# Rebalancing the ViT layer kernel across engines: weight low-part splits to GpSimd, row normalisation and the `gws` copy to ScalarE, and a reordered tile schedule

A Trainium2 kernel in raw Bass, reviewed for correctness before it was run.

## The reference

~~~python
import numpy as np
import jax
import jax.numpy as jnp
def _softmax(x, axis=-1):
    return jax.nn.softmax(x, axis=axis)
def _gelu(x):
    return jax.nn.gelu(x, approximate=True)
def _silu(x):
    return jax.nn.silu(x)
def _sigmoid(x):
    return jax.nn.sigmoid(x)
def _layernorm(x, axis=-1, eps=1e-05):
    m = jnp.mean(x, axis=axis, keepdims=True)
    v = jnp.var(x, axis=axis, keepdims=True)
    return (x - m) / jnp.sqrt(v + eps)
def _scatter_add(tgt, idx, src, axis=0):
    return tgt.at[idx].add(src)
def _segment_sum(src, seg, n):
    return jax.ops.segment_sum(src, seg, n)
kernel_name = 'mk_vit_tower_d1_tok_img768_r4_7cfedf'
def setup_inputs(seed: int=0):
    np.random.seed(seed)
    _w = jnp.asarray
    def _rec_inputs():
        import jax
        import jax.numpy as jnp
        _rk = jax.random.key(seed)
        x = -0.000147625 + 0.999875 * jax.random.normal(jax.random.fold_in(_rk, 1), (64, 12, 224, 224), jnp.float32)
        return x
    x = _rec_inputs()
    def _L0_tok_setup():
        import jax, jax.numpy as jnp
        import numpy as np
        IMG = 224
        PATCH = 16
        EMBED = 192
        C = 12
        B = 64
        key = jax.random.key(seed)
        k1, k2 = jax.random.split(key)
        x = jax.random.normal(k1, (B, C, IMG, IMG), dtype=jnp.float32)
        channel_weights = jax.random.normal(k2, (C, EMBED), dtype=jnp.float32)
        return {'x': x, 'channel_weights': channel_weights}
    _L0_tok_all = _L0_tok_setup()
    _L0_tok_in = {k: v for k, v in _L0_tok_all.items() if k in ('channel_weights',)}
    del _L0_tok_all
    def _L0_attn_setup():
        import jax, jax.numpy as jnp
        import numpy as np
        import math
        DIM = 192
        NUM_HEADS = 12
        HEAD_DIM = DIM // NUM_HEADS
        ORDER = 2
        SCALE = HEAD_DIM ** (-0.5)
        key = jax.random.key(seed)
        ks = jax.random.split(key, 5)
        B, N, C = (8, 256, DIM)
        x = jax.random.normal(ks[0], (B, N, C), dtype=jnp.float32)
        w_qkv = jax.random.normal(ks[1], (C, 3 * C), dtype=jnp.float32) * C ** (-0.5)
        w_proj = jax.random.normal(ks[2], (C, C), dtype=jnp.float32) * C ** (-0.5)
        b_proj = jax.random.normal(ks[3], (C,), dtype=jnp.float32) * 0.02
        return {'x': x, 'w_qkv': w_qkv, 'w_proj': w_proj, 'b_proj': b_proj}
    _L0_attn_all = _L0_attn_setup()
    _L0_attn_in = {k: v for k, v in _L0_attn_all.items() if k in ('w_qkv', 'w_proj', 'b_proj')}
    del _L0_attn_all
    def _L0_ffn_setup():
        import jax, jax.numpy as jnp
        import numpy as np
        E, C, F, K = (8, 192, 768, 2)
        key = jax.random.key(seed)
        k0, k1, k2, k3 = jax.random.split(key, 4)
        B, T = (8, 512)
        return {'x': jax.random.normal(k0, (B, T, C), jnp.float32), 'router_w': jax.random.normal(k1, (E, C), jnp.float32) * 0.02, 'w1': jax.random.normal(k2, (E, C, F), jnp.float32) * 0.02, 'b1': jnp.zeros((E, F), jnp.float32), 'w2': jax.random.normal(k3, (E, F, C), jnp.float32) * 0.02, 'b2': jnp.zeros((E, C), jnp.float32)}
    _L0_ffn_all = _L0_ffn_setup()
    _L0_ffn_in = {k: v for k, v in _L0_ffn_all.items() if k in ('router_w', 'w1', 'b1', 'w2', 'b2')}
    del _L0_ffn_all
    return {'x': x, 'L0_tok_channel_weights': _L0_tok_in['channel_weights'], 'L0_attn_w_qkv': _L0_attn_in['w_qkv'], 'L0_attn_w_proj': _L0_attn_in['w_proj'], 'L0_attn_b_proj': _L0_attn_in['b_proj'], 'L0_ffn_router_w': _L0_ffn_in['router_w'], 'L0_ffn_w1': _L0_ffn_in['w1'], 'L0_ffn_b1': _L0_ffn_in['b1'], 'L0_ffn_w2': _L0_ffn_in['w2'], 'L0_ffn_b2': _L0_ffn_in['b2']}
def reference(x, L0_tok_channel_weights, L0_attn_w_qkv, L0_attn_w_proj, L0_attn_b_proj, L0_ffn_router_w, L0_ffn_w1, L0_ffn_b1, L0_ffn_w2, L0_ffn_b2):
    import jax
    import jax.numpy as jnp
    def _L0_tok_ref(x, channel_weights):
        import jax, jax.numpy as jnp
        import numpy as np
        IMG = 224
        PATCH = 16
        EMBED = 192
        C = 12
        B = 64
        Bb, Cc, H, W = x.shape
        K = PATCH
        n = H // K
        pooled = x.reshape(Bb, Cc, n, K, n, K).sum(axis=(3, 5))
        out = jnp.einsum('bcij,ce->bije', pooled, channel_weights)
        return out.reshape(Bb, n * n, EMBED)
    def _L0_attn_ref(x, w_qkv, w_proj, b_proj):
        import jax, jax.numpy as jnp
        import numpy as np
        import math
        DIM = 192
        NUM_HEADS = 12
        HEAD_DIM = DIM // NUM_HEADS
        ORDER = 2
        SCALE = HEAD_DIM ** (-0.5)
        B, N, C = x.shape
        H, Dh = (NUM_HEADS, HEAD_DIM)
        qkv = (x @ w_qkv).reshape(B, N, 3, H, Dh)
        qkv = jnp.transpose(qkv, (2, 0, 3, 1, 4))
        q, k, v = (qkv[0], qkv[1], qkv[2])
        q = q * SCALE
        qk = jnp.einsum('bhnd,bhmd->bhnm', q, k)
        attn = jnp.ones_like(qk)
        x_power = qk
        for i in range(1, ORDER + 1):
            attn = attn + x_power / math.factorial(i)
            if i < ORDER:
                x_power = x_power * qk
        attn = jax.nn.relu(attn)
        attn = attn / jnp.sum(attn, axis=-1, keepdims=True)
        out = jnp.einsum('bhnm,bhmd->bhnd', attn, v)
        out = jnp.transpose(out, (0, 2, 1, 3)).reshape(B, N, C)
        return out @ w_proj + b_proj
    def _L0_ffn_ref(x, router_w, w1, b1, w2, b2):
        import jax, jax.numpy as jnp
        import numpy as np
        E, C, F, K = (8, 192, 768, 2)
        B, T, Cc = x.shape
        flat = x.reshape(-1, Cc)
        logits = flat @ router_w.T
        probs = jax.nn.softmax(logits.astype(jnp.float32), axis=-1)
        top_w, top_i = jax.lax.top_k(probs, K)
        top_w = (top_w / top_w.sum(-1, keepdims=True)).astype(x.dtype)
        out = jnp.zeros_like(flat)
        for e in range(E):
            w_e = jnp.sum(top_w * (top_i == e), axis=-1)[:, None]
            h = jax.nn.gelu(flat @ w1[e] + b1[e], approximate=False)
            out = out + w_e * (h @ w2[e] + b2[e])
        return out.reshape(B, T, Cc)
    h = _L0_tok_ref(x, L0_tok_channel_weights)
    h = h + _L0_attn_ref(_layernorm(h, axis=-1), L0_attn_w_qkv, L0_attn_w_proj, L0_attn_b_proj)
    h = h + _L0_ffn_ref(_layernorm(h, axis=-1), L0_ffn_router_w, L0_ffn_w1, L0_ffn_b1, L0_ffn_w2, L0_ffn_b2)
    return h
_drawn_inputs = setup_inputs
def setup_inputs(seed=0):
    import zlib
    import numpy as np
    out = dict(_drawn_inputs(seed))
    spreads = {'L0_ffn_b1': (0.0, 0.8), 'L0_ffn_b2': (0.0, 2.0)}
    factors = {'L0_attn_w_qkv': 8.0,
     'L0_attn_w_proj': 8.0,
     'L0_attn_b_proj': 172.344,
     'L0_ffn_router_w': 8.0,
     'L0_ffn_w1': 8.0,
     'L0_ffn_w2': 8.0}
    for name, (base, spread) in spreads.items():
        noise = np.random.default_rng([zlib.crc32(name.encode()), seed]).standard_normal(out[name].shape)
        drawn = base * np.exp(spread * noise) if base else spread * noise
        out[name] = jnp.asarray(drawn.astype(out[name].dtype))
    for name, factor in factors.items():
        out[name] = (out[name] * factor).astype(out[name].dtype)
    return out
~~~

## The kernel before

This version passed the check below.

Parts that the change does not touch are left out, as marked.

~~~python
from contextlib import ExitStack
import numpy as np
import concourse.bass as bass
from concourse import mybir
ALU = mybir.AluOpType
ACT = mybir.ActivationFunctionType
F32 = mybir.dt.float32
F32R = mybir.dt.float32r
BF16 = mybir.dt.bfloat16
I32 = mybir.dt.int32
U32 = mybir.dt.uint32
AX = mybir.AxisListType
B, C, IMG, PATCH = 64, 12, 224, 16
G = IMG // PATCH
NTOK = G * G
E = 192
HEADS, HD = 12, 16
NE, FF = 8, 768
EPS = 1e-5
IPS = 4
STEPS = B // IPS
TOK = NTOK // 2
NT = 2 * IPS
ROWP = IMG // 2
U = C + 1
NF = U * (U + 1) // 2
FOFF = [sum(U - a for a in range(i)) for i in range(U)]
HV = HD + 1
NV = HEADS * HV
ATT = E + U
KA = (ATT + 1) // 2
KB = ATT - KA
RES = E + NE
ROW = E + NE + 1
T = 512
TP = T // 128
MC = FF // 128
KH = E // 2
KB1 = E - 128
TOKENS = B * NTOK
CAP = TOKENS + T
IDLE = NE * CAP
CHUNKS = 2 * IPS
XSLOTS = 4
CH = C // 2
TILES_PER_STEP = 3
PRO = 4
TILES = 57
TAIL = (TILES - (STEPS - PRO) * TILES_PER_STEP) // TILES_PER_STEP
# ... lines 50 to 53 left out
_C = {}
_W = 0
# ... lines 56 to 61 left out
CONSTS = _W
def constants():
    c = np.zeros((128, CONSTS), np.float32)
    def put(name, a, rows):
        o, w = _C[name]
        c[:rows, o:o + w] = np.asarray(a, np.float32).reshape(rows, w)
# ... lines 68 to 71 left out
    put("spread", np.tile(np.eye(C), (1, IPS)), C)
# ... lines 73 to 93 left out
    put("iota", np.tile(np.arange(NE), (128, 1)), 128)
    put("base", np.tile(np.arange(NE) * CAP, (128, 1)), 128)
    t = np.arange(NT)
    put("ids", (t % IPS) * NTOK + (t // IPS) * TOK + np.arange(TOK)[:, None], TOK)
    put("tri", np.arange(TOK)[:, None] < np.where(np.arange(128) < TOK, np.arange(128), 0), TOK)
    pad = np.arange(TOKENS, TOKENS + T, dtype=np.int32).reshape(128, TP)
    return c, pad
STEP_ALONE = """S1 S2 P P P P P P P P S3 P P S4 P P P P P S5 S6 P P P S7 P P P P P P S8 P P P P P P P R
                P P P P P P P P P P P P P P P P P S9 Q0 Q1 Q2 Q3""".split()
ORDER = [
    """M0 S1 M1 Z1 K P S2 P M2 P N0 P M3 W0 P X0 N1 L P P M4 P X1 P N2 P M5 S3 W1 J P P N3 P Z0 S4 P P P""".split(),
    """M0 <N4 P M1 <N5 <Y <A S5 Z1 K P M2 P N0 P M3 S6 W0 P X0 N1 P L P M4 P X1 S7 N2 P P M5 W1 J P P N3 P P Z0 S8 P P""".split(),
    """M0 <N4 P M1 <N5 <Y <A R Z1 K P M2 S9 P N0 Q0 P M3 W0 P X0 N1 P Q1 L M4 P X1 P N2 P Q2 M5 W1 J P N3 P P Z0 P P
       Q3 N4 P N5 Y A P""".split(),
]
PARTS = IPS * C
assert STEP_ALONE.count("P") == sum(o.count("P") for o in ORDER) == PARTS
def vit_layer(nc, x, cw, w_qkv, w_proj, b_proj, router, w1, b1, w2, b2, consts, padids, out):
    rows_d = nc.dram_tensor("rows_d", [IDLE + T, ROW], F32, kind="Internal").ap()
    b2_d = nc.dram_tensor("b2_d", [NE, 3, E], BF16, kind="Internal").ap()
    with ExitStack() as ctx:
        def sb(name, shape, dt=F32):
            return ctx.enter_context(nc.sbuf_tensor(name, shape, dt))
        def sem(name):
            return ctx.enter_context(nc.semaphore(name))
        ps = ctx.enter_context(nc.psum_tensor("ps", [128, 8, 512], F32))
# ... lines 120 to 152 left out
        phiT = sb("phiT", [NF, NT * TOK])
        gws = sb("gws", [NF, IPS, NV])
        us = sb("us", [NF, HEADS, IPS, HV])
        rden = sb("rden", [TOK, 2, HEADS])
        att = sb("att", [TOK, NT, ATT])
        attA = sb("attA", [KA, NT * TOK])
        attB = sb("attB", [KB, NT * TOK])
        h1s = sb("h1s", [TOK, NT, RES])
        stats = sb("stats", [TOK, NT, 6])
        mv = sb("mv", [TOK, NT, 2])
        var2 = sb("var2", [TOK, NT])
        rstd2 = sb("rstd2", [TOK, NT])
        top = sb("top", [TOK, NT, NE])
        topi = sb("topi", [TOK, NT, NE], U32)
        gap = sb("gap", [TOK, NT])
        th = sb("th", [TOK, NT])
        idxf = sb("idxf", [TOK, 2, NT])
        hot = sb("hot", [TOK, 2 * NT, NE])
        hotw = sb("hotw", [TOK, 2 * NT, NE])
        gk = sb("gk", [TOK, 2, NT])
        mask = sb("mask", [TOK, (NT + 1) * NE], BF16)
        ids = sb("ids", [TOK, NT])
# ... lines 175 to 177 left out
        sloti = sb("sloti", [TOK, 2 * NT], I32)
        rows = sb("rows", [TOK, NT, ROW])
        endi = sb("endi", [1, NE], I32)
        cons = sb("cons", [128, NE])
# ... lines 182 to 189 left out
        xr = sb("xr", [128, 3, TP, ROW])
        w1r = sb("w1r", [128, 2, FF])
        w1h = sb("w1h", [128, 2, FF], F32R)
        w1l = sb("w1l", [128, 2, FF], F32R)
        w2r = sb("w2r", [128, MC, E])
        w2h = sb("w2h", [128, MC, E], F32R)
        w2l = sb("w2l", [128, MC, E], F32R)
# ... lines 197 to 208 left out
        wqkv = w1r[0:KH].rearrange("p a f -> p (a f)")[:, 0:2 * 3 * E].rearrange("p (a f) -> p a f", a=2)
        def const(name, rows=128):
            o, w = _C[name]
            return cst[0:rows, o:o + w]
# ... lines 213 to 217 left out
        SETUP = {
            "pool": ["zeros", "fills", "pad"],
            "dve": ["copies", "cwc", "router", "cwT", "rtT", "gram", "wide", "mix", "amat"]
                   + [f"score{h}" for h in range(HEADS)] + ["score", "b2"],
# ... lines 222 to 238 left out
        s_phi = sem("phi_ready")
        s_g, s_phT = sem("moments_ready"), sem("phiT_turned")
        s_gts, s_phTs = sem("moments_copied"), sem("phiT_copied")
        s_gw, s_gws = sem("gw_ready"), sem("gw_copied")
        s_u, s_us = sem("u_ready"), sem("u_copied")
        s_num, s_att = sem("num_ready"), sem("att_ready")
        s_turn, s_tA, s_tB = sem("att_turned"), sem("attT_by_act"), sem("attT_by_dve")
        s_res, s_h1 = sem("residual_ready"), sem("residual_copied")
        s_stored = sem("residual_stored")
        s_gap, s_th = sem("gap_ready"), sem("tanh_ready")
        s_mask, s_rank = sem("mask_ready"), sem("rank_ready")
        s_slots = sem("slots_ready")
        s_listed = sem("rows_listed")
        s_pick = sem("tile_picked")
        s_free = sem("tile_buffers_free")
        s_xt, s_xa, s_xd = sem("rows_turned"), sem("xT_by_act"), sem("xT_by_dve")
        s_w1h, s_w1l = sem("w1_high_ready"), sem("w1_low_ready")
        s_w2h, s_w2l = sem("w2_high_ready"), sem("w2_low_ready")
        s_h, s_hT, s_hl = sem("hidden_ready"), sem("hidden_gelu"), sem("hidden_low_ready")
        s_n, s_y, s_ys = sem("chunk_added"), sem("y_ready"), sem("y_scaled")
# ... lines 259 to 262 left out
        NUMB, TURN, RESB = (1, 2, 0, 1), (2, 0, 1, 2), (0, 1, 2, 0)
        HB, XB = (3, 4, 5, 3, 5, 4), (4, 3)
# ... lines 265 to 269 left out
            return (j - buf) * 16 + 48
        wv3 = const("wvinit", U).rearrange("p (h v) -> p h v", h=HEADS)
        xv = x.rearrange("b c (p r) w -> b p c (r w)", r=2)
        outv = out[0:TOKENS].rearrange("(b h p) e -> b p h e", h=2, p=TOK)
        def tiles_do(eng, handlers, s=None, j=None, with_tiles=True, with_step=True, pooling=True):
            part = 0
            for b, names in enumerate(ORDER if with_tiles else [STEP_ALONE]):
                for name in names:
                    before = name[0] == "<"
                    if name[before] in "LJZKMWXNYA":
                        if with_tiles and name[before] in handlers:
                            handlers[name[before]](j + b - before, b - before,
                                                   *([int(name[before + 1:])] if name[before + 1:] else []))
                    elif name[0] == "P":
                        if with_step and pooling and "P" in handlers:
                            handlers["P"](s, part)
                        part += 1
                    elif with_step:
                        if name[0] == "Q":
                            if "Q" in handlers:
                                handlers["Q"](s, int(name[1:]))
                        elif name in handlers:
                            handlers[name](s)
        def schedule(eng, handlers, start=None, prime=None, before_tail=None):
            with eng.Fori(0, PRO) as s:
                if start:
                    start(s)
                tiles_do(eng, handlers, s=s, with_tiles=False)
            if prime:
                prime()
            with eng.Fori(PRO, STEPS - 1) as s:
                if start:
# ... lines 302 to 314 left out
        def _(sp):
# ... lines 316 to 333 left out
            for k in range(XSLOTS, CHUNKS):
                sp.wait_ge(s_pooled, CH * (k - XSLOTS + 1))
                load_chunk(0, k)
            set_wait(sp, "pool", "pad")
            sp.dma_start(rows_d[IDLE:IDLE + T].rearrange("(p n) c -> p n c", n=TP), pad[:]).then_inc(d_pad, 16)
            sp.dma_start(out[TOKENS:TOKENS + T].rearrange("(p n) c -> p n c", n=TP),
# ... lines 340 to 351 left out
            def load_rows(j, buf, listed):
# ... lines 353 to 355 left out
                sp.wait_ge(s_free, j + 1)
                sp.wait_ge(s_listed, listed)
                w = d_rows[buf]
                sp.dma_start(xr[:, buf], rows_d[bass.ds(row, T)]
# ... lines 360 to 364 left out
            def load_w1(j, buf, first=False):
                e = sp.value_load(seli[0:1, buf, 0:1], min_val=0, max_val=NE - 1)
                if not first:
                    sp.wait_ge(s_w1l, 2 * j)
                for dst, src in ((w1r[:, 0], w1[bass.ds(e, 1), 0:128]), (w1r[0:KB1, 1], w1[bass.ds(e, 1), 128:E]),
                                 (w1r[KB1:128, 1], w1[bass.ds(e, 1), 128:E])):
                    sp.dma_start(dst, src.rearrange("b p f -> p (b f)")).then_inc(d_w1, 16)
            def load_w2(j, buf, first=False):
                e = sp.value_load(seli[0:1, buf, 0:1], min_val=0, max_val=NE - 1)
                if not first:
                    sp.wait_ge(s_w2l, 2 * j)
                sp.dma_start(w2r[:], w2[bass.ds(e, 1)].rearrange("b (m p) f -> p (b m) f", p=128)).then_inc(d_w2, 16)
            listed = [None]
            def L(j, b):
# ... lines 379 to 381 left out
            def K(j, b):
                load_w2(j + 1, (b + 1) % 3)
            def S8(s):
                sp.wait_ge(s_h1, s * IPS + IPS)
                for hf in range(2):
                    sp.dma_start(outv[bass.ds(s * IPS, IPS), :, hf].rearrange("b p e -> p b e"),
                                 h1s[:, hf * IPS:(hf + 1) * IPS, 0:E]).then_inc(d_h1, 16)
            handlers = {"P": P, "L": L, "J": J, "K": K, "S8": S8}
            with sp.Fori(0, PRO) as s:
# ... lines 391 to 416 left out
            for buf in range(3):
                sp.wait_ge(d_rows[buf], 48 * ((TILES + 4 - buf) // 3))
        @block.gpsimd
        def _(pool):
            pool.sem_inc(s_stored, 1)
            pool.sem_inc(s_listed, 1)
            pool.sem_inc(s_free, 3)
            given("pool", "zeros", nc.gpsimd.memset(pad[:], 0.0))
            nc.gpsimd.memset(phi[:, :, 0:1], 1.0)
            nc.gpsimd.memset(att[:, :, ATT - 1:ATT], 1.0)
            nc.gpsimd.memset(mask[:], 0.0)
            nc.gpsimd.memset(ones[:], 1.0)
            nc.gpsimd.memset(cwT[:, :, 0:1], 0.0)
            given("pool", "fills", nc.gpsimd.memset(rstd1[:], 1.0))
            pool.wait_ge(d_w, 16 * 9)
            set_wait(pool, "pool", "zeros")
            given("pool", "pad", nc.gpsimd.tensor_copy(pad[:, :, ROW - 1:ROW].bitcast(I32), padi[:].unsqueeze(2)))
            def Q(s, q):
                if q == 0:
                    wait_first(pool, s_slots, s + 1)
                for t in (2 * q, 2 * q + 1):
                    for k in range(2):
                        pool.indirect_dma_start(
                            rows_d, bass.IndirectOffsetOnAxis(ap=sloti[:, k * NT + t:k * NT + t + 1], axis=0),
                            rows[:, t, :], None).then_inc(d_scat, 16)
                if q == 3:
                    pool.wait_ge(d_scat, s * (32 * NT) + 32 * NT)
                    pool.wait_ge(d_h1, s * 32 + 32)
                    pool.sem_inc(s_stored, 1)
                    pool.sem_inc(s_listed, 1)
            def A(j, b):
                wait_first(pool, s_ys, j * TP + 2 * TP)
                for n in range(TP):
                    pool.indirect_dma_start(
                        out, bass.IndirectOffsetOnAxis(ap=xr[:, b, n, ROW - 1:ROW].bitcast(I32), axis=0),
                        ys[:, b, n, :], None, compute_op=ALU.add).then_inc(d_add, 16)
                pool.wait_ge(d_add, j * (16 * TP) + 16 * TP)
                pool.sem_inc(s_free, 1)
            schedule(pool, {"Q": Q, "A": A})
        @block.scalar
        def _(act):
            copy = nc.scalar.copy
            act.sem_inc(s_ys, TP)
            act.sem_inc(s_hT, 1)
            set_wait(act, "pe", "turned")
            turned = ps[0:KH, 1, 0:4 * KA].rearrange("p (a k) -> p a k", a=4)
            copy(resT[:, 0:2, :], turned[:, 0:2, :])
            given("act", "resT", copy(resT[:, 2:4, 0:KB], turned[:, 2:4, 0:KB]))
            set_wait(act, "pe", "logits")
            copy(resA[:, E:RES], ps[0:KA, 3, 0:NE])
            given("act", "logits", copy(resB[:, E:RES], ps[0:KB, 3, NE:2 * NE]))
            set_wait(act, "pe", "values")
            given("act", "values", copy(wv3[:, :, 0:HD], ps[0:U, 4, 0:E].rearrange("p (h d) -> p h d", h=HEADS)))
            set_wait(act, "pe", "qk")
            given("act", "qk", copy(qk[:].rearrange("p a h u -> p (a h u)"), ps[0:HD, 5, 0:2 * HEADS * U]))
            set_wait(act, "pe", "bmat")
            given("act", "bmat", copy(bmat.rearrange("p (a b) f -> p a (b f)", b=2), ps[0:U, 0:6, 0:4 * NF]))
            for h in range(HEADS):
                set_wait(act, "pe", f"factors{h}")
                if h >= 2:
                    set_wait(act, "dve", f"score{h - 2}")
                given("act", f"factors{h}", copy(afac[:, h % 2], factors(h)[:, 1]))
            def S1(s):
                act.wait_ge(s_psum1, s + 1)
                copy(pT[:].rearrange("p i j -> p j i"),
                     ps[0:IPS * C, 0, 0:NTOK].rearrange("p (j i) -> p j i", j=G)).then_inc(s_pT, 1)
            def S3(s):
                act.wait_ge(s_g, s + 1)
                copy(gts[:].rearrange("p i f -> p (i f)"), ps[0:U, 0, 0:IPS * NF]).then_inc(s_gts, 1)
                act.wait_ge(s_phT, s + 1)
                copy(phiT[:].rearrange("p (a b) -> p a b", a=2), ps[0:NF, 1:3, 0:IPS * TOK]).then_inc(s_phTs, 1)
            def S5(s):
                act.wait_ge(s_u, s + 1)
                hh = HEADS // 2
                w = hh * IPS * HV
                copy(us[:, 0:hh].rearrange("p h i v -> p (h i v)"), ps[0:NF, 2, 0:w])
                copy(us[:, hh:HEADS].rearrange("p h i v -> p (h i v)"), ps[0:NF, 0, 0:w]).then_inc(s_us, 1)
            def S7(s):
                for g in range(2):
                    act.wait_ge(s_turn, s * 4 + 2 * g + 1)
                    copy(attA[:, g * IPS * TOK:(g + 1) * IPS * TOK],
                         ps[0:KA, TURN[2 * g], 0:IPS * TOK]).then_inc(s_tA, 1)
            def S8(s):
                act.wait_ge(s_stored, s + 1)
                for q in range(4):
                    act.wait_ge(s_res, s * 4 + q + 1)
                    copy(h1s[:, 2 * q:2 * q + 2, :],
                         ps[0:TOK, RESB[q], 0:2 * RES].rearrange("p (a r) -> p a r", a=2)).then_inc(s_h1, 1)
            def R(s):
                act.wait_ge(s_gap, s + 1)
                nc.scalar.activation(th[:], gap[:], ACT.Tanh, scale=0.5).then_inc(s_th, 1)
            def M(j, b, m):
                act.wait_ge(s_h, j * MC + m + 1)
                act.wait_ge(s_hl, j * MC + m + 1)
                act.wait_ge(s_n, j * MC + m + 1)
                for dst in (hh[:, m % 3, :], hf[:, m % 2, :]):
                    last = nc.scalar.activation(dst, ps[:, HB[m], :], ACT.Gelu, bias=b1s[:, b, m:m + 1])
                last.then_inc(s_hT, 1)
            def W(j, b, q, first=False):
                cols = slice(q * FF // 2, (q + 1) * FF // 2)
                if not first:
                    act.wait_ge(s_h, j * MC + 3 * q + 3)
                if q == 0:
                    act.wait_ge(d_w1, j * 48 + 96)
                copy(w1h[:, :, cols], w1r[:, :, cols]).then_inc(s_w1h, 1)
            def Z(j, b, q, first=False):
                nj = j + 1 - q
                if q == 0:
                    act.wait_ge(d_w2, nj * 16 + 16)
                if not first:
                    act.wait_ge(s_n, nj * MC + 3 * q)
                copy(w2h[:, 3 * q:3 * q + 3], w2r[:, 3 * q:3 * q + 3]).then_inc(s_w2h, 1)
            def X(j, b, q):
                nb = (b + 1) % 3
                act.wait_ge(s_xt, j * 2 + q + 3)
                if q == 0:
                    copy(xh[:, nb], ps[:, XB[0], :]).then_inc(s_xa, 1)
                else:
                    copy(xb[KB1:128, nb], ps[KB1:128, XB[1], :]).then_inc(s_xa, 1)
            def Y(j, b):
                act.wait_ge(s_gate, j + 1)
                for i in range(TP):
# ... lines 539 to 541 left out
                        act.wait_ge(s_n, j * MC + MC + 3)
                    nc.scalar.activation(ys[:, b, i, :], yout(i), ACT.Copy,
                                         scale=gate[:, b, i:i + 1]).then_inc(s_ys, 1)
            def prime():
                W(-1, -1, 0, first=True)
                W(-1, -1, 1, first=True)
                X(-1, -1, 0)
                X(-1, -1, 1)
                Z(-1, -1, 0, first=True)
            schedule(act, {"S1": S1, "S3": S3, "S5": S5, "S7": S7, "S8": S8, "R": R, "M": M, "W": W, "Z": Z,
                           "X": X, "Y": Y}, prime=prime)
        @block.tensor
        def _(pe):
            mm = nc.tensor.matmul
            ident = const("ident")
            pe.sem_inc(s_n, 3)
            def turn(dst, src):
                n = src.shape[0]
                return nc.tensor.transpose(dst, src, ident[0:n, 0:n])
            set_wait(pe, "dve", "router")
            for hf in range(2):
                cols = slice(hf * KH, (hf + 1) * KH)
                turn(ps[0:KH, 0, hf * C:(hf + 1) * C], cwc[:, cols])
                turn(ps[0:KH, 0, 64 + hf * NE:64 + (hf + 1) * NE], rts[:, cols])
                turn(ps[0:KH, 1, hf * KA:hf * KA + KA], resA[:, cols])
                last = turn(ps[0:KH, 1, (2 + hf) * KA:(2 + hf) * KA + KB], resB[:, cols])
            given("pe", "turned", last)
            set_wait(pe, "pool", "fills")
            set_wait(pe, "dve", "cwT")
            for hf in range(2):
# ... lines 572 to 614 left out
            set_wait(pe, "dve", "b2")
            def S1(s):
                pe.wait_ge(s_pooled, s * PARTS + PARTS)
                lhs = red[:].rearrange("p i c j -> p (i c) j")
# ... lines 619 to 621 left out
                last.then_inc(s_psum1, 1)
            def S2(s):
                pe.wait_ge(s_pT, s + 1)
                for hf in range(2):
# ... lines 626 to 628 left out
                last.then_inc(s_mix, 1)
            def S3(s):
                pe.wait_ge(s_phi, s + 1)
                for i in range(IPS):
# ... lines 633 to 639 left out
                last.then_inc(s_phT, 1)
            def S4(s):
                pe.wait_ge(s_gts, s + 1)
                pe.wait_ge(s_phTs, s + 1)
                for i in range(IPS):
                    last = mm(ps[0:NF, i // 2, (i % 2) * NV:(i % 2 + 1) * NV], gts[:, i, :],
                              const("wvinit", U), start=True, stop=True)
                last.then_inc(s_gw, 1)
            def S5(s):
                pe.wait_ge(s_gws, s + 1)
                for h in range(HEADS):
                    w = IPS * HV
# ... lines 652 to 654 left out
                last.then_inc(s_u, 1)
            def S6(s):
                pe.wait_ge(s_us, s + 1)
                for t in range(NT):
# ... lines 659 to 663 left out
                    if t % 2:
                        last.then_inc(s_num, 1)
            def S7(s):
                for g in range(2):
                    for c in range(2):
# ... lines 669 to 674 left out
                        last.then_inc(s_turn, 1)
            def S8(s):
                for q in range(4):
                    pe.wait_ge(s_tA, s * 2 + (1, 2, 2, 2)[q])
# ... lines 679 to 685 left out
                    last.then_inc(s_res, 1)
            def S9(s):
                pe.wait_ge(s_mask, s + 1)
                w = (NT + 1) * NE
# ... lines 690 to 693 left out
            def M(j, b, m):
                if m % 3 == 0:
                    pe.wait_ge(s_w1l, j * 2 + 1 + m // 3)
                if m == 0:
                    pe.wait_ge(s_xd, j * 2 + 2)
# ... lines 699 to 719 left out
            def N(j, b, m):
                if m % 3 == 0:
                    pe.wait_ge(s_w2l, j * 2 + 1 + m // 3)
                for n in range(TP):
                    cols = slice(n * 128, (n + 1) * 128)
# ... lines 725 to 736 left out
                last.then_inc(s_n, 1)
            def prime():
                X(-1, -1, 0, first=True)
                X(-1, -1, 1, first=True)
# ... lines 741 to 743 left out
        def _(dve):
            V = nc.vector
# ... lines 746 to 794 left out
            given("dve", "amat", V.scalar_tensor_tensor(
                out=amat[:], in0=ps[0:U, 6, 0:HEADS * U].rearrange("p (h u) -> p h u", h=HEADS), scalar=HD ** -0.5,
                in1=const("e00", U).unsqueeze(1).to_broadcast([U, HEADS, U]), op0=ALU.mult, op1=ALU.add))
            set_wait(dve, "pool", "fills")
            for h in range(HEADS):
                for p in range(PARTS * h // HEADS, PARTS * (h + 1) // HEADS):
# ... lines 801 to 813 left out
            def inverse_root(s, y, v):
                mark(V.tensor_scalar(y.bitcast(I32), v.bitcast(I32), -0.5, float(0x5f3759df), ALU.mult, ALU.add))
                own(s)
                for _ in range(3):
                    mark(V.tensor_tensor(newton[:, 0], y, y, ALU.mult))
                    own(s)
                    mark(V.scalar_tensor_tensor(out=newton[:, 1], in0=newton[:, 0], scalar=-0.5, in1=v,
                                                op0=ALU.mult, op1=ALU.mult))
                    own(s)
                    mark(V.scalar_tensor_tensor(out=y, in0=newton[:, 1], scalar=1.5, in1=y,
                                                op0=ALU.add, op1=ALU.mult))
                    own(s)
            att_ch = att[:, :, E:E + C]
            def S2(s):
                dve.wait_ge(s_mix, s + 1)
                mixed = ps[0:TOK, 1, 0:192].rearrange("p (a b c) -> p a b c", a=2, b=2 * IPS)
# ... lines 830 to 832 left out
                mark(V.tensor_tensor(prod[:].rearrange("p (a b) c -> p a b c", a=2), att4, mixed[:, :, IPS:2 * IPS],
                                     ALU.mult))
                own(s)
                mark(V.tensor_reduce(var1[:], prod[:], AX.X, ALU.add))
                own(s)
                mark(V.tensor_scalar(var1[:], var1[:], EPS, None, ALU.add))
                own(s)
                inverse_root(s, rstd1[:], var1[:])
                mark(V.tensor_tensor(phi[:, :, 1:U], att_ch, bc(rstd1[:], C), ALU.mult))
                own(s)
                for i in range(1, U):
                    last = V.tensor_tensor(phi[:, :, FOFF[i]:FOFF[i] + U - i], phi[:, :, i:U],
                                           phi[:, :, i:i + 1].to_broadcast([TOK, NT, U - i]), ALU.mult)
                last.then_inc(s_phi, 1)
            def S4(s):
                dve.wait_ge(s_gw, s + 1)
                V.tensor_copy(gws[:].rearrange("p (a b) v -> p a (b v)", a=2), ps[0:NF, 0:2, 0:2 * NV]).then_inc(s_gws, 1)
            def S6(s):
                for q in range(4):
                    dve.wait_ge(s_num, s * 4 + q + 1)
                    num = ps[0:TOK, NUMB[q], 0:2 * NV].rearrange("p (a h v) -> p a h v", a=2, h=HEADS)
                    if q:
                        dve.wait_ge(s_att, s * 4 + q)
                    mark(V.reciprocal(rden[:].unsqueeze(3), num[:, :, :, HD:HV]))
                    own(s)
                    V.tensor_tensor(att[:, 2 * q:2 * q + 2, 0:E].rearrange("p a (h d) -> p a h d", h=HEADS),
                                    num[:, :, :, 0:HD], bc(rden[:], HD), ALU.mult).then_inc(s_att, 1)
            def S7(s):
                for g in range(2):
                    dve.wait_ge(s_turn, s * 4 + 2 * g + 2)
                    V.tensor_copy(attB[:, g * IPS * TOK:(g + 1) * IPS * TOK],
                                  ps[0:KB, TURN[2 * g + 1], 0:IPS * TOK]).then_inc(s_tB, 1)
            def S8(s):
                for q in range(4):
                    dve.wait_ge(s_h1, s * 4 + q + 1)
                    for t in (2 * q, 2 * q + 1):
                        V.bn_stats(stats[:, t, :], h1s[:, t, 0:E])
                        last = V.max(top[:, t, :], h1s[:, t, E:RES])
                mark(last)
                own(s, alone=True)
                for t in range(NT):
                    V.bn_aggr(mv[:, t, :], stats[:, t, :])
                    last = V.max_index(topi[:, t, :], top[:, t, :], h1s[:, t, E:RES])
                mark(last)
                own(s, alone=True)
                V.tensor_scalar(var2[:].unsqueeze(2), mv[:, :, 1:2], EPS, None, ALU.add)
                V.tensor_tensor(gap[:].unsqueeze(2), top[:, :, 0:1], top[:, :, 1:2], ALU.subtract)
                mark(V.tensor_copy(idxf[:].rearrange("p k t -> p t k"), topi[:, :, 0:2]))
                own(s)
                mark(V.tensor_tensor(hot[:], bc(idxf[:].rearrange("p k t -> p (k t)"), NE),
                                     const("iota", TOK).unsqueeze(1).to_broadcast([TOK, 2 * NT, NE]), ALU.is_equal))
                own(s)
                V.tensor_tensor(mask[:, 0:NT * NE].rearrange("p (t e) -> p t e", t=NT), hot[:, 0:NT, :],
                                hot[:, NT:2 * NT, :], ALU.add).then_inc(s_mask, 1)
            def R(s):
                inverse_root(s, rstd2[:], var2[:])
                V.tensor_tensor(gap[:], gap[:], rstd2[:], ALU.mult).then_inc(s_gap, 1)
                dve.wait_ge(s_listed, s + 1)
                for t in range(NT):
                    V.tensor_scalar(rows[:, t, 0:E], h1s[:, t, 0:E], mv[:, t, 0:1], rstd2[:, t:t + 1],
                                    ALU.subtract, ALU.mult)
                mark(V.tensor_copy(rows[:, :, ROW - 1:ROW].bitcast(I32), ids[:].unsqueeze(2)))
                own(s)
                mark(V.tensor_scalar(ids[:], ids[:], float(IPS * NTOK), None, ALU.add))
                dve.wait_ge(s_th, s + 1)
                V.tensor_scalar(gk[:, 0], th[:], 0.5, 0.5, ALU.mult, ALU.add)
                mark(V.tensor_scalar(gk[:, 1], th[:], -0.5, 0.5, ALU.mult, ALU.add))
                own(s)
                mark(V.tensor_tensor(hotw[:], hot[:], bc(gk[:].rearrange("p k t -> p (k t)"), NE), ALU.mult))
                own(s)
                mark(V.tensor_tensor(rows[:, :, E:E + NE], hotw[:, 0:NT, :], hotw[:, NT:2 * NT, :], ALU.add))
            def S9(s):
                dve.wait_ge(s_rank, s + 1)
                own(s)
                mark(V.tensor_tensor(pos[:].rearrange("p (t e) -> p t e", t=NT),
                                ps[0:TOK, 2, 0:NT * NE].rearrange("p (t e) -> p t e", t=NT),
                                base[0:TOK].unsqueeze(1).to_broadcast([TOK, NT, NE]), ALU.add))
                own(s)
                mark(V.tensor_tensor(base[:], ps[:, 2, NT * NE:(NT + 1) * NE], base[:], ALU.add))
                own(s)
                mark(V.tensor_tensor(hotw[:].rearrange("p (k t) e -> p k (t e)", k=2),
                                     hot[:].rearrange("p (k t) e -> p k (t e)", k=2),
                                     pos[:].unsqueeze(1).to_broadcast([TOK, 2, NT * NE]), ALU.mult))
                own(s)
                mark(V.tensor_reduce(slotf[:], hotw[:], AX.X, ALU.add))
# ... lines 918 to 923 left out
            primed = []
            def S1(s):
                pos_["step"] = 0
                if primed:
                    count_rows(s - PRO + 2)
            def L(j, b):
# ... lines 930 to 942 left out
                then(V.scalar_tensor_tensor(out=cons[:], in0=hotE[:, nb], scalar=float(T), in1=cons[:],
                                            op0=ALU.mult, op1=ALU.add))
                then(V.tensor_scalar(pick[:, 3:4], pick[:, 2:3], -1.0, float(IDLE), ALU.mult, ALU.add))
                then(V.scalar_tensor_tensor(out=pick[:, 4:5], in0=pick[:, 3:4], scalar=pick[:, 1:2],
                                            in1=pick[:, 2:3], op0=ALU.mult, op1=ALU.add))
                V.tensor_copy(seli[0:1, nb, 0:1], pick[0:1, 0:1])
                V.tensor_copy(seli[0:1, nb, 1:2], pick[0:1, 4:5]).then_inc(s_pick, 1)
                assert pos_["pick"] == links["pick"], pos_
            def X(j, b, q, first=False):
                nb = (b + 1) % 3
                if q == 0:
                    dve.wait_ge(s_xa, j * 2 + 3)
                    V.tensor_tensor(xl[:, nb], ps[:, XB[0], :], xh[:, nb].bitcast(F32), ALU.subtract).then_inc(s_xd, 1)
                    dve.wait_ge(d_rows[nb], tile_landed(j + 1, nb))
                    if not first:
                        dve.wait_ge(s_gate, j + 1)
                    mark(V.tensor_tensor(gmul[:], xr[:, nb, :, E:E + NE],
                                         hotE[:, nb].unsqueeze(1).to_broadcast([128, TP, NE]), ALU.mult), "gate")
                    pos_["gate"] = 1
                    own(j + 1, "gate")
                    V.tensor_reduce(gate[:, nb], gmul[:], AX.X, ALU.add).then_inc(s_gate, 1)
                else:
                    dve.wait_ge(s_xa, j * 2 + 4)
                    V.tensor_tensor(xb[0:KB1, nb], ps[KB1:128, XB[1], :], xb[KB1:128, nb].bitcast(F32),
                                    ALU.subtract).then_inc(s_xd, 1)
            def M(j, b, m):
                dve.wait_ge(s_hT, j * MC + m + 2)
                V.tensor_tensor(hl[:, m % 3, :], hf[:, m % 2, :], hh[:, m % 3, :].bitcast(F32),
                                ALU.subtract).then_inc(s_hl, 1)
            def W(j, b, q):
                cols = slice(q * FF // 2, (q + 1) * FF // 2)
                dve.wait_ge(s_w1h, j * 2 + 3 + q)
                V.tensor_tensor(w1l[:, 0, cols], w1r[:, 0, cols], w1h[:, 0, cols].bitcast(F32), ALU.subtract)
                V.tensor_tensor(w1l[KB1:128, 1, cols], w1r[KB1:128, 1, cols], w1h[KB1:128, 1, cols].bitcast(F32),
                                ALU.subtract).then_inc(s_w1l, 1)
            def Z(j, b, q):
                dve.wait_ge(s_w2h, j * 2 + (3, 2)[q])
                V.tensor_tensor(w2l[:, 3 * q:3 * q + 3], w2r[:, 3 * q:3 * q + 3], w2h[:, 3 * q:3 * q + 3].bitcast(F32),
                                ALU.subtract).then_inc(s_w2l, 1)
            def prime():
                primed.append(True)
                count_rows(1)
                L(-2, -2)
                L(-1, -1)
                W(-1, -1, 0)
                W(-1, -1, 1)
                X(-1, -1, 0, first=True)
                X(-1, -1, 1)
                Z(-1, -1, 0)
            def list_ends():
                V.tensor_copy(endi[:], base[0:1, :]).then_inc(s_ends, 1)
                count_rows(STEPS - PRO + 2)
            schedule(dve, {"P": P, "S1": S1, "S2": S2, "S4": S4, "S6": S6, "S7": S7, "S8": S8, "R": R, "S9": S9, "L": L, "M": M,
                           "W": W, "Z": Z, "X": X},
                     prime=prime, before_tail=list_ends)
    return nc
_INS = ["x", "L0_tok_channel_weights", "L0_attn_w_qkv", "L0_attn_w_proj", "L0_attn_b_proj", "L0_ffn_router_w",
        "L0_ffn_w1", "L0_ffn_b1", "L0_ffn_w2", "L0_ffn_b2"]
def kernel(**inputs):
    import concourse.bacc as bacc
    from concourse.bass_utils import run_bass_kernel_spmd as run
    nc = bacc.Bacc("TRN2", target_bir_lowering=False, num_devices=1)
    arrays, args = {}, []
    def give(name, a):
        arrays[name] = np.ascontiguousarray(a)
        args.append(nc.dram_tensor(name, arrays[name].shape, mybir.dt.from_np(arrays[name].dtype),
# ... lines 1009 to 1016 left out
    args.append(nc.dram_tensor("result", (TOKENS + T, E), F32, kind="ExternalOutput").ap())
# ... lines 1018 to 1021 left out
~~~

## The change

The change takes work off VectorE. The low halves of the expert weights (`w1l`, `w2l`) are now computed on GpSimd, and the `gws` evacuation and the second layer norm of the routed rows move to ScalarE as `Identity(rstd2 * h + shift2)`. The scatter-add of a finished tile is split into an issue step `A` and a completion step `F`, so GpSimd can split weights while those DMAs are in flight. `ORDER` is rearranged so that `Z1` and `K` come earlier and the row scatters `Q0` to `Q2` come later.

~~~diff
--- before.py
+++ after.py
@@ -101,11 +101,11 @@
 STEP_ALONE = """S1 S2 P P P P P P P P S3 P P S4 P P P P P S5 S6 P P P S7 P P P P P P S8 P P P P P P P R
                 P P P P P P P P P P P P P P P P P S9 Q0 Q1 Q2 Q3""".split()
 ORDER = [
     """M0 S1 M1 Z1 K P S2 P M2 P N0 P M3 W0 P X0 N1 L P P M4 P X1 P N2 P M5 S3 W1 J P P N3 P Z0 S4 P P P""".split(),
-    """M0 <N4 P M1 <N5 <Y <A S5 Z1 K P M2 P N0 P M3 S6 W0 P X0 N1 P L P M4 P X1 S7 N2 P P M5 W1 J P P N3 P P Z0 S8 P P""".split(),
-    """M0 <N4 P M1 <N5 <Y <A R Z1 K P M2 S9 P N0 Q0 P M3 W0 P X0 N1 P Q1 L M4 P X1 P N2 P Q2 M5 W1 J P N3 P P Z0 P P
-       Q3 N4 P N5 Y A P""".split(),
+    """M0 <N4 P M1 <N5 <Y Z1 <A K S5 P M2 P N0 P M3 S6 W0 P <F X0 N1 P L P M4 P X1 S7 N2 P P M5 W1 J P P N3 P P Z0 S8 P P""".split(),
+    """M0 <N4 P M1 <N5 <Y Z1 <A K R P M2 S9 P N0 P M3 W0 P <F X0 N1 P Q0 L M4 P X1 P N2 Q1 P M5 W1 J P N3 Q2 P P Z0 P P
+       Q3 N4 P N5 Y A F P""".split(),
 ]
 PARTS = IPS * C
 assert STEP_ALONE.count("P") == sum(o.count("P") for o in ORDER) == PARTS
 def vit_layer(nc, x, cw, w_qkv, w_proj, b_proj, router, w1, b1, w2, b2, consts, padids, out):
@@ -161,8 +161,9 @@
         stats = sb("stats", [TOK, NT, 6])
         mv = sb("mv", [TOK, NT, 2])
         var2 = sb("var2", [TOK, NT])
         rstd2 = sb("rstd2", [TOK, NT])
+        shift2 = sb("shift2", [TOK, NT])
         top = sb("top", [TOK, NT, NE])
         topi = sb("topi", [TOK, NT, NE], U32)
         gap = sb("gap", [TOK, NT])
         th = sb("th", [TOK, NT])
@@ -244,9 +245,9 @@
         s_num, s_att = sem("num_ready"), sem("att_ready")
         s_turn, s_tA, s_tB = sem("att_turned"), sem("attT_by_act"), sem("attT_by_dve")
         s_res, s_h1 = sem("residual_ready"), sem("residual_copied")
         s_stored = sem("residual_stored")
-        s_gap, s_th = sem("gap_ready"), sem("tanh_ready")
+        s_gap, s_th, s_norm = sem("gap_ready"), sem("tanh_ready"), sem("rows_normalised")
         s_mask, s_rank = sem("mask_ready"), sem("rank_ready")
         s_slots = sem("slots_ready")
         s_listed = sem("rows_listed")
         s_pick = sem("tile_picked")
@@ -275,9 +276,9 @@
             part = 0
             for b, names in enumerate(ORDER if with_tiles else [STEP_ALONE]):
                 for name in names:
                     before = name[0] == "<"
-                    if name[before] in "LJZKMWXNYA":
+                    if name[before] in "LJZKMWXNYAF":
                         if with_tiles and name[before] in handlers:
                             handlers[name[before]](j + b - before, b - before,
                                                    *([int(name[before + 1:])] if name[before + 1:] else []))
                     elif name[0] == "P":
@@ -432,8 +433,9 @@
             set_wait(pool, "pool", "zeros")
             given("pool", "pad", nc.gpsimd.tensor_copy(pad[:, :, ROW - 1:ROW].bitcast(I32), padi[:].unsqueeze(2)))
             def Q(s, q):
                 if q == 0:
+                    wait_first(pool, s_norm, s + 1)
                     wait_first(pool, s_slots, s + 1)
                 for t in (2 * q, 2 * q + 1):
                     for k in range(2):
                         pool.indirect_dma_start(
@@ -449,11 +451,25 @@
                 for n in range(TP):
                     pool.indirect_dma_start(
                         out, bass.IndirectOffsetOnAxis(ap=xr[:, b, n, ROW - 1:ROW].bitcast(I32), axis=0),
                         ys[:, b, n, :], None, compute_op=ALU.add).then_inc(d_add, 16)
+            def F(j, b):
                 pool.wait_ge(d_add, j * (16 * TP) + 16 * TP)
                 pool.sem_inc(s_free, 1)
-            schedule(pool, {"Q": Q, "A": A})
+            def W(j, b, q):
+                cols = slice(q * FF // 2, (q + 1) * FF // 2)
+                pool.wait_ge(s_w1h, j * 2 + 3 + q)
+                nc.gpsimd.tensor_tensor(w1l[:, :, cols], w1r[:, :, cols], w1h[:, :, cols].bitcast(F32),
+                                        ALU.subtract).then_inc(s_w1l, 1)
+            def Z(j, b, q):
+                pool.wait_ge(s_w2h, j * 2 + (3, 2)[q])
+                nc.gpsimd.tensor_tensor(w2l[:, 3 * q:3 * q + 3], w2r[:, 3 * q:3 * q + 3], w2h[:, 3 * q:3 * q + 3].bitcast(F32),
+                                ALU.subtract).then_inc(s_w2l, 1)
+            def prime():
+                W(-1, -1, 0)
+                W(-1, -1, 1)
+                Z(-1, -1, 0)
+            schedule(pool, {"Q": Q, "A": A, "F": F, "W": W, "Z": Z}, prime=prime)
         @block.scalar
         def _(act):
             copy = nc.scalar.copy
             act.sem_inc(s_ys, TP)
@@ -484,8 +500,11 @@
                 act.wait_ge(s_g, s + 1)
                 copy(gts[:].rearrange("p i f -> p (i f)"), ps[0:U, 0, 0:IPS * NF]).then_inc(s_gts, 1)
                 act.wait_ge(s_phT, s + 1)
                 copy(phiT[:].rearrange("p (a b) -> p a b", a=2), ps[0:NF, 1:3, 0:IPS * TOK]).then_inc(s_phTs, 1)
+            def S4(s):
+                act.wait_ge(s_gw, s + 1)
+                copy(gws[:].rearrange("p (a b) v -> p a (b v)", a=2), ps[0:NF, 0:2, 0:2 * NV]).then_inc(s_gws, 1)
             def S5(s):
                 act.wait_ge(s_u, s + 1)
                 hh = HEADS // 2
                 w = hh * IPS * HV
@@ -504,8 +523,13 @@
                          ps[0:TOK, RESB[q], 0:2 * RES].rearrange("p (a r) -> p a r", a=2)).then_inc(s_h1, 1)
             def R(s):
                 act.wait_ge(s_gap, s + 1)
                 nc.scalar.activation(th[:], gap[:], ACT.Tanh, scale=0.5).then_inc(s_th, 1)
+                act.wait_ge(s_listed, s + 1)
+                for t in range(NT):
+                    last = nc.scalar.activation(rows[:, t, 0:E], h1s[:, t, 0:E], ACT.Identity,
+                                                bias=shift2[:, t:t + 1], scale=rstd2[:, t:t + 1])
+                last.then_inc(s_norm, 1)
             def M(j, b, m):
                 act.wait_ge(s_h, j * MC + m + 1)
                 act.wait_ge(s_hl, j * MC + m + 1)
                 act.wait_ge(s_n, j * MC + m + 1)
@@ -547,9 +571,9 @@
                 W(-1, -1, 1, first=True)
                 X(-1, -1, 0)
                 X(-1, -1, 1)
                 Z(-1, -1, 0, first=True)
-            schedule(act, {"S1": S1, "S3": S3, "S5": S5, "S7": S7, "S8": S8, "R": R, "M": M, "W": W, "Z": Z,
+            schedule(act, {"S1": S1, "S3": S3, "S4": S4, "S5": S5, "S7": S7, "S8": S8, "R": R, "M": M, "W": W, "Z": Z,
                            "X": X, "Y": Y}, prime=prime)
         @block.tensor
         def _(pe):
             mm = nc.tensor.matmul
@@ -843,11 +867,8 @@
                 for i in range(1, U):
                     last = V.tensor_tensor(phi[:, :, FOFF[i]:FOFF[i] + U - i], phi[:, :, i:U],
                                            phi[:, :, i:i + 1].to_broadcast([TOK, NT, U - i]), ALU.mult)
                 last.then_inc(s_phi, 1)
-            def S4(s):
-                dve.wait_ge(s_gw, s + 1)
-                V.tensor_copy(gws[:].rearrange("p (a b) v -> p a (b v)", a=2), ps[0:NF, 0:2, 0:2 * NV]).then_inc(s_gws, 1)
             def S6(s):
                 for q in range(4):
                     dve.wait_ge(s_num, s * 4 + q + 1)
                     num = ps[0:TOK, NUMB[q], 0:2 * NV].rearrange("p (a h v) -> p a h v", a=2, h=HEADS)
@@ -885,13 +906,12 @@
                 V.tensor_tensor(mask[:, 0:NT * NE].rearrange("p (t e) -> p t e", t=NT), hot[:, 0:NT, :],
                                 hot[:, NT:2 * NT, :], ALU.add).then_inc(s_mask, 1)
             def R(s):
                 inverse_root(s, rstd2[:], var2[:])
+                V.scalar_tensor_tensor(out=shift2[:].unsqueeze(2), in0=mv[:, :, 0:1], scalar=-1.0,
+                                       in1=rstd2[:].unsqueeze(2), op0=ALU.mult, op1=ALU.mult)
                 V.tensor_tensor(gap[:], gap[:], rstd2[:], ALU.mult).then_inc(s_gap, 1)
                 dve.wait_ge(s_listed, s + 1)
-                for t in range(NT):
-                    V.tensor_scalar(rows[:, t, 0:E], h1s[:, t, 0:E], mv[:, t, 0:1], rstd2[:, t:t + 1],
-                                    ALU.subtract, ALU.mult)
                 mark(V.tensor_copy(rows[:, :, ROW - 1:ROW].bitcast(I32), ids[:].unsqueeze(2)))
                 own(s)
                 mark(V.tensor_scalar(ids[:], ids[:], float(IPS * NTOK), None, ALU.add))
                 dve.wait_ge(s_th, s + 1)
@@ -968,33 +988,19 @@
             def M(j, b, m):
                 dve.wait_ge(s_hT, j * MC + m + 2)
                 V.tensor_tensor(hl[:, m % 3, :], hf[:, m % 2, :], hh[:, m % 3, :].bitcast(F32),
                                 ALU.subtract).then_inc(s_hl, 1)
-            def W(j, b, q):
-                cols = slice(q * FF // 2, (q + 1) * FF // 2)
-                dve.wait_ge(s_w1h, j * 2 + 3 + q)
-                V.tensor_tensor(w1l[:, 0, cols], w1r[:, 0, cols], w1h[:, 0, cols].bitcast(F32), ALU.subtract)
-                V.tensor_tensor(w1l[KB1:128, 1, cols], w1r[KB1:128, 1, cols], w1h[KB1:128, 1, cols].bitcast(F32),
-                                ALU.subtract).then_inc(s_w1l, 1)
-            def Z(j, b, q):
-                dve.wait_ge(s_w2h, j * 2 + (3, 2)[q])
-                V.tensor_tensor(w2l[:, 3 * q:3 * q + 3], w2r[:, 3 * q:3 * q + 3], w2h[:, 3 * q:3 * q + 3].bitcast(F32),
-                                ALU.subtract).then_inc(s_w2l, 1)
             def prime():
                 primed.append(True)
                 count_rows(1)
                 L(-2, -2)
                 L(-1, -1)
-                W(-1, -1, 0)
-                W(-1, -1, 1)
                 X(-1, -1, 0, first=True)
                 X(-1, -1, 1)
-                Z(-1, -1, 0)
             def list_ends():
                 V.tensor_copy(endi[:], base[0:1, :]).then_inc(s_ends, 1)
                 count_rows(STEPS - PRO + 2)
-            schedule(dve, {"P": P, "S1": S1, "S2": S2, "S4": S4, "S6": S6, "S7": S7, "S8": S8, "R": R, "S9": S9, "L": L, "M": M,
-                           "W": W, "Z": Z, "X": X},
+            schedule(dve, {"P": P, "S1": S1, "S2": S2, "S6": S6, "S7": S7, "S8": S8, "R": R, "S9": S9, "L": L, "M": M, "X": X},
                      prime=prime, before_tail=list_ends)
     return nc
 _INS = ["x", "L0_tok_channel_weights", "L0_attn_w_qkv", "L0_attn_w_proj", "L0_attn_b_proj", "L0_ffn_router_w",
         "L0_ffn_w1", "L0_ffn_b1", "L0_ffn_w2", "L0_ffn_b2"]
~~~

## The check

The check is the build for the chip, then a run in the instruction-level simulator with its race detector on. The run must end, and the outputs must be finite and agree with the reference within bounds. The ways it can end:

A. it passes
B. a data race: two accesses to the same memory (SBUF, PSUM or DRAM) that nothing orders, a PSUM bank conflict among them
C. a semaphore race: a wait that different increments can meet, or an increment or clear that is not ordered with a wait and can change what the wait sees
D. deadlock or hang: instructions wait on each other for ever, whether the build finds the cycle, the simulator stops, or the run times out
E. NaN or inf turns up in an output or on the way
F. wrong values: finite, but they differ from the reference by more than the check allows
G. a read of memory that was never written or still holds another tile's data, or an access out of bounds
H. the build refuses the kernel: no space, an operand or instruction that the hardware rules do not allow, or a check of the builder such as low-precision accumulation
I. the chip stops the program with an error

## The review, before the run

**Schedule.** Each new `ORDER` string still holds 16 `P`, so the sum is 48 = `PARTS` and the assert holds. `F` is in the letter list, and `<F` calls `F(j-1, b-1)`. Every new wait looks back to an earlier item, or to another engine's half of the same item.

**`w1l`, `w1r`, `w1h`.**
- GpSimd `W(j,q)` waits `s_w1h >= 2j+3+q`. ScalarE's `W` gives that after `s_h >= j*MC+3q+3`, so PE has finished reading that half of `w1l`.
- ScalarE's next write of `w1h` follows PE's `M`, which waited `s_w1l`, so GpSimd has read the old half.
- `s_w1l` still rises once per half. The prime gives 2 and trip j ends at 2j+4, which matches `load_w1`'s `2*j` and PE's `j*2+1+m//3`.
- The write now also covers `w1l[0:KB1, 1]`. Its sources are loaded by the second DMA of `load_w1` and copied by ScalarE. VectorE never wrote those rows in the loop, so at most they add a low-times-low term.

**`w2l`.** The counts run `Z0(-1)`=1, `Z1(j)`=2j+2, `Z0(j)`=2j+3. They match PE `N` and `load_w2(j+1)`, which waits 2j+2. ScalarE's `s_n` waits protect PE's reads: `Z1` waits for `N5(j-1)` and `Z0` for `N2(j)`. `Z1` still comes before `K`.

**Prime.** GpSimd waits only for `s_w1h` 1 and 2 and `s_w2h` 1, all from ScalarE's prime. No cycle arises. Setup data aliased in `w1r` is ordered through ScalarE's earlier steps.

**`A` and `F`.** GpSimd runs `A(j)`, `F(j)`, `A(j+1)` in that order, so only one tile's adds are in flight and `d_add >= 64j+64` is met by that tile's four DMAs alone. `L(j)` loads tile j+2 and needs `s_free >= j+3`. Three initial counts plus `F(0..j-1)` give exactly that, and `F(j-1)` precedes `L(j)` in every section.

**Row normalisation.**
- `shift2` is written before the `gap` product that raises `s_gap`, on the in-order VectorE, and `inverse_root` ends in `own(s)`.
- ScalarE's read of its own `h1s` copies is ordered through `s_h1`, VectorE, then `s_gap`.
- VectorE's next write of `rstd2` and `shift2` follows ScalarE `S1` (`s_pT`), PE `S2` and `s_mix`, so the previous step's reads are over.
- `rows` is rewritten after `s_listed >= s+1`. The columns ScalarE writes (0:192) and VectorE writes (192:201) are disjoint.
- `Q0` waits both `s_norm` and `s_slots`, and all 201 columns are written.
- `h1s` is rewritten after `s_stored`, which follows `Q3` and its `d_h1` wait.

**`gws`.** ScalarE reads PSUM banks 0 and 1 after `s_gw`. PE `S5` waits `s_gws` before reusing bank 0. PE `S4(s)` follows `S5(s-1)`, so the rewrite of `gws` is safe.

**Orderings VectorE no longer gets.** This area deserves the least trust, because VectorE lost its waits on `s_w1h`, `s_w2h` and `s_gw`.
- The first `P` in `ORDER[0]` comes before `S2`, so the rewrite of `red` must follow PE `S1`. It does: VectorE `M1` waits `s_hT` from ScalarE `M1`, which follows ScalarE `S1` and its `s_psum1` wait.
- `seli` is rewritten in `L(j)` after VectorE `X0(j-1)` waited for rows issued by SP `L(j-2)`. That comes after `K(j-2)`, the last reader.
- `gate`, `hl` and `xl` keep their `s_xa` and `s_hT` waits.
- The removed VectorE instructions carried no `mark`, so the `own` counts do not shift.

**Rules and numerics.** GpSimd touches only SBUF, as the Trainium skill's page "PSUM — Partial Sum Buffer" requires. Operands start at partition 0. `Identity` with per-partition scale and bias fits the affine form on the skill's page "ScalarE: Activation LUTs". `h*rstd - mean*rstd` differs from the old form only by fp32 rounding. `shift2` costs 32 bytes per partition. What is left is a builder objection to a float32r output from GpSimd, or an effect in the omitted lines.

Chances: A 87, B 4, C 1, D 2, E 1, F 1, G 1, H 3, I 0.

Forecast: A

## The result

The version passed the check.

## An earlier try

An earlier version of this change failed with a data race:

~~~text
RaceCondition: Serialization hazard (Pool instruction with Q7 core 4 reading SBUF partitions 64-79 then Pool instruction with Q7 core 0 reading SBUF partitions 64-79): the earlier instruction is Pool instruction #78 and engine Pool is only synchronized with Pool instructions through #12 when the current instruction issues; two Q7 cores both reading, or both writing, the same 16 SBUF partitions at the same time can corrupt data and hang the Pool engine (seen on trn2 hardware). Make the Pool engine wait for the earlier instruction's completion before it issues the current one.
Earlier instruction:
I-1306 :  PL TensorTensor wait:S[w1_high_ready]>=1 out=[dt.float32r@w1l_set:[[1536, 128], [1, 384]]] in=[dt.float32@w1r_set:[[1536, 128], [1, 384]], dt.float32@w1h_set:[[1536, 128], [1, 384]]] op=AluOpType.subtract 
Current instruction:
I-1307 :  PL TensorTensor out=[dt.float32r@w1l_set+99072:[[1536, 64], [1, 384]]] in=[dt.float32@w1r_set+99072:[[1536, 64], [1, 384]], dt.float32@w1h_set+99072:[[1536, 64], [1, 384]]] op=AluOpType.subtract  update:S[w1_low_ready]++1
~~~

From that version to this one:

~~~diff
--- before.py
+++ after.py
@@ -452,21 +452,20 @@
                     pool.indirect_dma_start(
                         out, bass.IndirectOffsetOnAxis(ap=xr[:, b, n, ROW - 1:ROW].bitcast(I32), axis=0),
                         ys[:, b, n, :], None, compute_op=ALU.add).then_inc(d_add, 16)
             def F(j, b):
                 pool.wait_ge(d_add, j * (16 * TP) + 16 * TP)
                 pool.sem_inc(s_free, 1)
             def W(j, b, q):
                 cols = slice(q * FF // 2, (q + 1) * FF // 2)
                 pool.wait_ge(s_w1h, j * 2 + 3 + q)
-                nc.gpsimd.tensor_tensor(w1l[:, 0, cols], w1r[:, 0, cols], w1h[:, 0, cols].bitcast(F32), ALU.subtract)
-                nc.gpsimd.tensor_tensor(w1l[KB1:128, 1, cols], w1r[KB1:128, 1, cols], w1h[KB1:128, 1, cols].bitcast(F32),
-                                ALU.subtract).then_inc(s_w1l, 1)
+                nc.gpsimd.tensor_tensor(w1l[:, :, cols], w1r[:, :, cols], w1h[:, :, cols].bitcast(F32),
+                                        ALU.subtract).then_inc(s_w1l, 1)
             def Z(j, b, q):
                 pool.wait_ge(s_w2h, j * 2 + (3, 2)[q])
                 nc.gpsimd.tensor_tensor(w2l[:, 3 * q:3 * q + 3], w2r[:, 3 * q:3 * q + 3], w2h[:, 3 * q:3 * q + 3].bitcast(F32),
                                 ALU.subtract).then_inc(s_w2l, 1)
             def prime():
                 W(-1, -1, 0)
                 W(-1, -1, 1)
                 Z(-1, -1, 0)
             schedule(pool, {"Q": Q, "A": A, "F": F, "W": W, "Z": Z}, prime=prime)
~~~

## Why

**Weight splits on GpSimd.** This was the riskiest place, and the earlier try decides it. That version gave Pool two subtracts in a row, and the printed diff to the passing version changes only the body of `W`.

The second subtract began at offset 99072 = 64 × 1536 + 768. That is partition 64, second plane. The message says Q7 core 0 then read partitions 64-79, while core 4 read them in the first subtract. The bytes were disjoint, so no data dependence existed. The tool refused two cores reading the same 16 partitions with no wait between.

The passing `W` is one instruction, `w1l[:, :, cols]`, from partition 0 over all 128. `Z` also spans 128 partitions from 0. In `W`, `W`, `Z` of `prime` each group of 16 partitions therefore stays with the same core. The Trainium skill's page "GPSIMD Engine Reference" says that consecutive Pool instructions are no barrier between Q7 cores. That is why the start partition matters.

**Counts for the low halves.** `W(j, q)` splits tile j+1.
- Pool waits `s_w1h` at `2j+3+q` and raises `s_w1l` to the same value.
- PE needs `j*2+1+m//3` for tile j.
- `load_w1` for tile j+2 needs 2j+4, which `W(j, 1)` gives.
- Before that, ScalarE waits `s_h >= j*MC + 3*q + 3`, so PE has finished with the old half.
- For `w2`, the sequence is `Z0(-1)`=1, `Z1(0)`=2, `Z0(0)`=3. The wait `j * 2 + (3, 2)[q]` matches it.

**Scatter-adds.** `A` issues four DMAs and `F` waits `d_add` at `j * (16 * TP) + 16 * TP`. On Pool each `F` comes before the next `A`. Two tiles' accumulates into `out` therefore never overlap, and the count of 64 per tile has one meaning. `s_free` starts at 3, so `F(j-1)` supplies the third buffer's release. Losing one `<F` from `ORDER` would leave `s_free` one further short in each trip, and SP would come to wait for ever in `load_rows` (not run).

**Rows written by two engines.** ScalarE now writes columns 0:192 of `rows`, and VectorE writes the rest.
- `s_slots` follows the tanh through `gk`, but the eight `Identity` activations come after the tanh on ScalarE. In `STEP_ALONE`, `s_slots` therefore does not cover them. In `ORDER[2]` it does: VectorE's `M2` waits `s_hT` from ScalarE's `M2`, which follows them, and comes before `S9`.
- `wait_first(pool, s_norm, s + 1)` covers them in both. Without it the scatter of a `STEP_ALONE` step could read rows still being written (not run).
- The new `act.wait_ge(s_listed, s + 1)` keeps ScalarE off `rows` until the previous step's scatters have landed.

**`shift2`, `rstd2`, `h1s`.** `shift2` is written ahead of the `gap` product that raises `s_gap`. With the order swapped, `s_gap` would not cover it (not run). ScalarE's read of its own `h1s` copies is ordered through `s_h1`, VectorE and `s_gap`. VectorE's next write of `rstd2` comes after `s_norm`, `s_stored` and the next `s_h1`.

**`gws`.** ScalarE reads banks 0 and 1 after `s_gw`, and PE `S5` waits `s_gws`. PE `S4` of the next step follows `S5`, so the rewrite is ordered.

**Numerics.** `h*rstd - mean*rstd` is the old expression rearranged, and the check accepted its rounding.

**Not settled.** The PE lines that read `w1l` are left out. Whether the new rows `w1l[0:KB1, 1]` enter a product is therefore not shown; the pass says only that the result stays within bounds. No single wait was removed in a run.

## On a chip

The pass covers the Q7 hazard as the simulator models it, and the tool message calls that hazard "seen on trn2 hardware". Nothing shown is a run of this version on a chip, so its behaviour there and any gain in time remain open.

## The review in hindsight

The forecast was right. The deciding steps were the counts for `w1l`, `w2l` and `d_add`, and the finding that "`Q0` waits both `s_norm` and `s_slots`".

One real gap remains. The review checked GpSimd's subtracts against other engines only. It never asked whether two Pool instructions in a row are ordered among the Q7 cores. The relevant fact, "Operands start at partition 0", appears only under operand rules, although it is what keeps each core on its own partitions. The wider write was noticed ("The write now also covers `w1l[0:KB1, 1]`") and judged for its sources and its effect on the sum, not for its start partition.

The review put least trust in "Orderings VectorE no longer gets". The earlier try failed instead in GpSimd's `W`. Comparing the removed VectorE `W`, with its second subtract at `KB1:128`, against the single Pool instruction would have shown that place before any run.

## What to carry to other kernels

When elementwise work moves from VectorE to GpSimd, compare the start partitions of all Pool instructions that have no wait for completion between them, not just adjacent ones. If they differ, two Q7 cores can touch the same 16 partitions with nothing between them, even where no byte is shared. Giving the instructions the same start, as the single 128-partition subtract did, removes this pairing of cores; otherwise wait for the first one's completion. Data dependences between Pool instructions need their own check.
